# A change to a kernel

A Trainium2 kernel in Tile for eight cores. Each change is traced through the code before it is run; then its result is given, and at the end why.

## The inputs

From the reference program:

~~~python
kernel_name = 'mk_macaron_d1_jaxref_r8_1e8380'
~~~

The reference program's inputs, by name, type and shape, before any split over the cores:

~~~text
L0_attn_x: bfloat16 [32, 256, 128]
L0_attn_in_w1: bfloat16 [512, 128]
L0_attn_conv_w1: bfloat16 [256, 1, 4]
L0_attn_conv_b1: bfloat16 [256]
L0_attn_xp_w1: bfloat16 [40, 256]
L0_attn_dtp_w1: bfloat16 [256, 8]
L0_attn_dtp_b1: bfloat16 [256]
L0_attn_A_log1: bfloat16 [256, 16]
L0_attn_Dvec1: bfloat16 [256]
L0_attn_out_w1: bfloat16 [128, 256]
L0_attn_in_w2: bfloat16 [512, 128]
L0_attn_conv_w2: bfloat16 [256, 1, 4]
L0_attn_conv_b2: bfloat16 [256]
L0_attn_xp_w2: bfloat16 [40, 256]
L0_attn_dtp_w2: bfloat16 [256, 8]
L0_attn_dtp_b2: bfloat16 [256]
L0_attn_A_log2: bfloat16 [256, 16]
L0_attn_Dvec2: bfloat16 [256]
L0_attn_out_w2: bfloat16 [128, 256]
L0_ffn_gate_w: bfloat16 [8, 128]
L0_ffn_wg: bfloat16 [8, 512, 128]
L0_ffn_wu: bfloat16 [8, 512, 128]
L0_ffn_wd: bfloat16 [8, 128, 512]
~~~

## The kernel

This version passes the check below.

~~~python
import numpy as np
from concourse import mybir
import concourse.bass as bass
AF = mybir.ActivationFunctionType
ALU = mybir.AluOpType
AX = mybir.AxisListType
BF = mybir.dt.bfloat16
F32 = mybir.dt.float32
NB, L, H = 4, 256, 128
E, I = 8, 512
DI, NS, K = 256, 16, 4
P = 128
def input_shard_spec():
    return {"L0_attn_x": (("core_a", "core_b", "hbm"), None, None)}
def kernel(tc, ins, outs):
    nc = tc.nc
    V, S, G, T = nc.vector, nc.scalar, nc.gpsimd, nc.tensor
    x_in = ins["L0_attn_x"]
    out = outs[0]
    ident_d = nc.inline_tensor(np.eye(P, dtype=np.float32), name="ident_c")
    anti_d = nc.inline_tensor(np.ascontiguousarray(np.eye(P, dtype=np.float32)[::-1]), name="anti_c")
    from contextlib import ExitStack
    es = ExitStack()
    cp = es.enter_context(tc.sbuf_pool(name="const", bufs=1))
    wp = es.enter_context(tc.sbuf_pool(name="work", bufs=2))
    pp = es.enter_context(tc.psum_pool(name="ps", bufs=1))
    dp = es.enter_context(tc.tile_pool(name="dram", bufs=2, space=bass.MemoryType.DRAM))
    def psum(tag, shape, dt=F32, bufs=None):
        return pp.tile(shape, dt, name=tag, tag=tag, bufs=bufs)
    identf = cp.tile([P, P], F32, name="identf")
    antif = cp.tile([P, P], F32, name="antif")
    ident = cp.tile([P, P], BF, name="ident")
    anti = cp.tile([P, P], BF, name="anti")
    nc.sync.dma_start(out=identf[:], in_=ident_d[:, :])
    nc.scalar.dma_start(out=antif[:], in_=anti_d[:, :])
    V.tensor_copy(ident[:], identf[:])
    V.tensor_copy(anti[:], antif[:])
    ebase = cp.tile([P, 2, 8], F32, name="ebase")
    V.memset(ebase[:], float(np.e))
    ones1 = cp.tile([P, 1], F32, name="ones1")
    V.memset(ones1[:], 1.0)
    mhalf = cp.tile([P, 2], F32, name="mhalf")
    V.memset(mhalf[:], -0.5)
    x_sb = []
    for b in range(NB):
        xb = cp.tile([P, 2, H], BF, name=f"xb{b}")
        xf = cp.tile([P, 2, H], F32, name=f"xf{b}")
        nc.sync.dma_start(out=xb[:], in_=x_in[b].rearrange("(k p) h -> p k h", p=P))
        V.tensor_copy(xf[:], xb[:])
        x_sb.append(xf)
    gate_n = cp.tile([E, H], BF, name="gate_n")
    nc.sync.dma_start(out=gate_n[:], in_=ins["L0_ffn_gate_w"][:, :])
    gateT = cp.tile([H, E], BF, name="gateT")
    tp = psum("mm", [P, 1024], BF, 2)
    T.transpose(tp[:, :E], gate_n[:], ident[:E, :E])
    V.tensor_copy(gateT[:], tp[:, :E])
    wgT = cp.tile([H, E, I], BF, name="wgT")
    wuT = cp.tile([H, E, I], BF, name="wuT")
    wdT = cp.tile([P, E, 4, H], BF, name="wdT")
    def load_expert(e):
        wgn = wp.tile([P, 4, H], BF, name="wgn", bufs=3)
        wun = wp.tile([P, 4, H], BF, name="wun", bufs=3)
        wdn = wp.tile([H, I], BF, name="wdn", bufs=3)
        nc.sync.dma_start(out=wgn[:], in_=ins["L0_ffn_wg"][e].rearrange("(p c) h -> p c h", c=4))
        nc.scalar.dma_start(out=wun[:], in_=ins["L0_ffn_wu"][e].rearrange("(p c) h -> p c h", c=4))
        nc.sync.dma_start(out=wdn[:], in_=ins["L0_ffn_wd"][e])
        t1 = psum("mm", [P, 1024], BF, 2)
        for c in range(4):
            T.transpose(t1[:, c * P:(c + 1) * P], wgn[:, c], ident[:])
        for c in range(4):
            T.transpose(t1[:, 512 + c * P:512 + (c + 1) * P], wun[:, c], ident[:])
        V.tensor_copy(wgT[:, e], t1[:, :512])
        S.copy(wuT[:, e], t1[:, 512:])
        t2 = psum("mm", [P, 1024], BF, 2)
        wv = wdn[:].rearrange("h (p c) -> h c p", c=4)
        for c in range(4):
            T.transpose(t2[:, c * P:(c + 1) * P], wv[:, c], ident[:])
        V.tensor_copy(wdT[:, e], t2[:, :512].rearrange("p (c h) -> p c h", c=4))
    M = []
    def load_mamba(s):
        m = {}
        inw = wp.tile([P, 4, H], BF, name="inw")
        nc.sync.dma_start(out=inw[:], in_=ins["L0_attn_in_w" + s].rearrange("(c p) h -> p c h", p=P))
        small = wp.tile([P, 2, 31], BF, name="small")
        for (nm, lo, w) in (("conv_w", 0, 4), ("conv_b", 4, 1), ("dtp_w", 5, 8), ("dtp_b", 13, 1),
                            ("A_log", 14, 16), ("Dvec", 30, 1)):
            a = ins["L0_attn_" + nm + s]
            src = a.rearrange("(c p) -> p c", p=P).unsqueeze(2) if len(a.shape) == 1 else (
                a.rearrange("(c p) o k -> p c (o k)", p=P) if len(a.shape) == 3 else a.rearrange("(c p) k -> p c k", p=P))
            nc.scalar.dma_start(out=small[:, :, lo:lo + w], in_=src, allow_slow_non_contiguous=True)
        smf = cp.tile([P, 2, 31], F32, name="smf" + s)
        V.tensor_copy(smf[:], small[:])
        m["sm"] = smf
        A = cp.tile([P, 2, NS], F32, name="A" + s)
        S.activation(A[:], smf[:, :, 14:30], AF.Exp)
        V.tensor_scalar(A[:], A[:], -1.0, None, ALU.mult)
        m["A"] = A
        xpn = wp.tile([40, DI], BF, name="xpn")
        nc.sync.dma_start(out=xpn[:], in_=ins["L0_attn_xp_w" + s][:, :])
        ouw = wp.tile([P, DI], BF, name="ouw")
        nc.sync.dma_start(out=ouw[:], in_=ins["L0_attn_out_w" + s][:, :])
        cw = wp.tile([P, 2, 4, H], BF, name="cw")
        for h in range(2):
            for k in range(4):
                V.tensor_scalar(cw[:, h, k], inw[:, h], smf[:, h, k:k + 1], None, ALU.mult)
        xiT = cp.tile([H, 2, 4, P], BF, name="xiT" + s)
        t1 = psum("mm", [P, 1024], BF, 2)
        for h in range(2):
            for k in range(4):
                T.transpose(t1[:, (h * 4 + k) * P:(h * 4 + k + 1) * P], cw[:, h, k], ident[:])
        S.copy(xiT[:].rearrange("p a b c -> p (a b c)"), t1[:])
        zT = cp.tile([H, 2, P], BF, name="zT" + s)
        outT = cp.tile([P, 2, H], BF, name="outT" + s)
        xpT = cp.tile([P, 2, 40], BF, name="xpT" + s)
        dtT = wp.tile([8, 2, P], BF, name="dtT")
        t2 = psum("mm", [P, 1024], BF, 2)
        for h in range(2):
            T.transpose(t2[:, h * P:(h + 1) * P], inw[:, 2 + h], ident[:])
            T.transpose(t2[:, 256 + h * P:256 + (h + 1) * P], ouw[:, h * P:(h + 1) * P], ident[:])
            T.transpose(t2[:, 512 + h * 40:512 + (h + 1) * 40], xpn[:, h * P:(h + 1) * P], ident[:40, :40])
            T.transpose(t2[:8, 640 + h * P:640 + (h + 1) * P], small[:, h, 5:13], ident[:])
        V.tensor_copy(zT[:].rearrange("p a b -> p (a b)"), t2[:, :256])
        V.tensor_copy(outT[:].rearrange("p a b -> p (a b)"), t2[:, 256:512])
        V.tensor_copy(xpT[:].rearrange("p a b -> p (a b)"), t2[:, 512:592])
        V.tensor_copy(dtT[:].rearrange("p a b -> p (a b)"), t2[:8, 640:896])
        t3 = psum("mm", [P, 512], F32, 2)
        for h in range(2):
            T.matmul(t3[:, h * 256:(h + 1) * 256], xpn[:8, h * P:(h + 1) * P], dtT[:].rearrange("p a b -> p (a b)"),
                     start=True, stop=True)
        wdt = cp.tile([P, 2, DI], BF, name="wdt" + s)
        V.tensor_copy(wdt[:].rearrange("p a b -> p (a b)"), t3[:])
        dD = cp.tile([P, 2, P], BF, name="dD" + s)
        for h in range(2):
            V.tensor_scalar(dD[:, h], ident[:], smf[:, h, 30:31], None, ALU.mult)
        m.update(xiT=xiT, zT=zT, outT=outT, xpT=xpT, wdt=wdt, dD=dD)
        M.append(m)
    def layernorm(b):
        xf = x_sb[b]
        st = wp.tile([P, 2, 6], F32, name="st", bufs=4)
        mv = wp.tile([P, 2, 2], F32, name="mv", bufs=4)
        rs = wp.tile([P, 2], F32, name="rs", bufs=4)
        xn = wp.tile([P, 2, H], BF, name="xn", bufs=4)
        for k in range(2):
            V.bn_stats(st[:, k], xf[:, k])
            V.bn_aggr(mv[:, k], st[:, k])
        V.tensor_scalar(rs[:], mv[:, :, 1], 1e-5, None, ALU.add)
        G.tensor_tensor(rs[:], rs[:], mhalf[:], ALU.pow)
        for k in range(2):
            V.tensor_scalar(xn[:, k], xf[:, k], mv[:, k, 0:1], rs[:, k:k + 1], ALU.subtract, ALU.mult)
        return xn
    def moe(b):
        xn = layernorm(b)
        tx = psum("mm", [P, 1024], BF, 2)
        for k in range(2):
            T.transpose(tx[:, k * P:(k + 1) * P], xn[:, k], ident[:])
        xnT = wp.tile([H, 2 * P], BF, name="xnT", bufs=3)
        S.copy(xnT[:], tx[:, :256])
        lg_ps = psum("mm", [P, 512], F32, 2)
        for k in range(2):
            T.matmul(lg_ps[:, k * 8:(k + 1) * 8], xnT[:, k * P:(k + 1) * P], gateT[:], start=True, stop=True)
        lg = wp.tile([P, 2, 8], F32, name="lg", bufs=3)
        V.tensor_copy(lg[:].rearrange("p a b -> p (a b)"), lg_ps[:, :16])
        srt = wp.tile([P, 2, 8], F32, name="srt", bufs=3)
        for k in range(2):
            V.max(srt[:, k], lg[:, k])
        d = wp.tile([P, 2, 8], F32, name="d", bufs=3)
        V.tensor_tensor(d[:], lg[:], srt[:, :, 0:1].broadcast_to([P, 2, 8]), ALU.subtract)
        G.tensor_tensor(d[:], ebase[:], d[:], ALU.pow)
        msk = wp.tile([P, 2, 8], F32, name="msk", bufs=3)
        V.tensor_tensor(msk[:], lg[:], srt[:, :, 1:2].broadcast_to([P, 2, 8]), ALU.is_ge)
        V.tensor_tensor(d[:], d[:], msk[:], ALU.mult)
        sm = wp.tile([P, 2], F32, name="sm", bufs=3)
        V.reduce_sum(sm[:], d[:], axis=AX.X)
        V.reciprocal(sm[:], sm[:])
        V.tensor_scalar(sm[:], sm[:], 0.5, None, ALU.mult)
        w = wp.tile([P, 2, 8], BF, name="w", bufs=3)
        V.tensor_tensor(w[:], d[:], sm[:].unsqueeze(2).broadcast_to([P, 2, 8]), ALU.mult)
        wt_ps = psum("mm", [P, 1024], BF, 2)
        for k in range(2):
            T.transpose(wt_ps[:8, k * P:(k + 1) * P], w[:, k], ident[:])
        wt = wp.tile([8, 256], BF, name="wt", bufs=3)
        V.tensor_copy(wt[:], wt_ps[:8, :256])
        wt_d = dp.tile([8, 256], BF, name="wt_d")
        nc.sync.dma_start(out=wt_d[:], in_=wt[:])
        wrep = wp.tile([P, 8, 256], BF, name="wrep", bufs=2)
        nc.sync.dma_start(out=wrep[:], in_=wt_d[:].unsqueeze(0).broadcast_to([P, 8, 256]))
        xw = wp.tile([H, 8, 256], BF, name="xw", bufs=2)
        V.tensor_tensor(xw[:], wrep[:], xnT[:].unsqueeze(1).broadcast_to([P, 8, 256]), ALU.mult)
        acc = psum("acc", [P, 2, H], F32, 1)
        yield
        for e in range(E):
            for cp2 in range(2):
                g = psum("g", [P, 2, 256], F32, 2)
                u = psum("u", [P, 2, 256], F32, 2)
                for c in range(2):
                    ic = cp2 * 2 + c
                    T.matmul(g[:, c], wgT[:, e, ic * P:(ic + 1) * P], xnT[:], start=True, stop=True)
                for c in range(2):
                    ic = cp2 * 2 + c
                    T.matmul(u[:, c], wuT[:, e, ic * P:(ic + 1) * P], xw[:, e], start=True, stop=True)
                sg = wp.tile([P, 2, 256], BF, name="sg", bufs=4)
                S.activation(sg[:], g[:], AF.Silu)
                hd = wp.tile([P, 2, 256], BF, name="hd", bufs=4)
                V.tensor_tensor(hd[:], sg[:], u[:], ALU.mult)
                for c in range(2):
                    ic = cp2 * 2 + c
                    for k in range(2):
                        T.matmul(acc[:, k], hd[:, c, k * P:(k + 1) * P], wdT[:, e, ic],
                                 start=(e == 0 and ic == 0 and k == 0), stop=(e == E - 1 and ic == 3), skip_group_check=True)
                yield
        V.tensor_tensor(x_sb[b][:], x_sb[b][:], acc[:], ALU.add)
        yield
    def mamba(b):
        xn = layernorm(b)
        yield
        for r in range(2):
            m = M[r]
            sm = m["sm"]
            tx = psum("mm", [P, 512], F32, 2)
            for k in range(2):
                if r == 0:
                    T.matmul(tx[:, k * P:(k + 1) * P], xn[:, k], ident[:], start=True, stop=True)
                else:
                    T.matmul(tx[:, k * P:(k + 1) * P], xn[:, 1 - k], anti[:], start=True, stop=True)
            xT = wp.tile([H, 4 + L], BF, name="xT", bufs=2)
            G.memset(xT[:, :4], 0.0)
            S.copy(xT[:, 4:], tx[:, :256])
            xc_ps = psum("mm", [P, 2, 256], F32, 2)
            for h in range(2):
                for k in range(4):
                    T.matmul(xc_ps[:, h], m["xiT"][:, h, k], xT[:, 1 + k:1 + k + L], start=(k == 0), stop=(k == 3))
            xc = wp.tile([P, 2, L], BF, name="xc", bufs=2)
            for h in range(2):
                S.activation(xc[:, h], xc_ps[:, h], AF.Silu, bias=sm[:, h, 4:5])
            z_ps = psum("mm", [P, 2, 256], F32, 2)
            for h in range(2):
                T.matmul(z_ps[:, h], m["zT"][:, h], xT[:, 4:], start=True, stop=True)
            sz = wp.tile([P, 2, L], BF, name="sz", bufs=2)
            S.activation(sz[:], z_ps[:], AF.Silu)
            bc_ps = psum("mm", [P, 512], F32, 2)
            for h in range(2):
                T.matmul(bc_ps[:32, :256], m["xpT"][:, h, 8:40], xc[:, h], start=(h == 0), stop=(h == 1))
            bc = wp.tile([32, L], BF, name="bc", bufs=2)
            V.tensor_copy(bc[:], bc_ps[:32, :256])
            bc_d = dp.tile([32, L], BF, name="bc_d")
            nc.sync.dma_start(out=bc_d[:], in_=bc[:])
            bcr = wp.tile([P, 32, L], BF, name="bcr", bufs=2)
            nc.sync.dma_start(out=bcr[:], in_=bc_d[:].unsqueeze(0).broadcast_to([P, 32, L]))
            dl_ps = psum("mm", [P, 2, 256], F32, 2)
            for h in range(2):
                for kk in range(2):
                    T.matmul(dl_ps[:, h], m["wdt"][:, kk, h * P:(h + 1) * P], xc[:, kk], start=(kk == 0), stop=(kk == 1))
            lo = wp.tile([P, 2, L], F32, name="lo", bufs=2)
            for h in range(2):
                V.tensor_scalar(lo[:, h], dl_ps[:, h], sm[:, h, 13:14], 30.0, ALU.add, ALU.min)
            S.activation(lo[:], lo[:], AF.Exp)
            S.activation(lo[:], lo[:], AF.Ln, bias=ones1[:])
            dl = wp.tile([P, 2, L], F32, name="dl", bufs=2)
            for h in range(2):
                V.scalar_tensor_tensor(dl[:, h], dl_ps[:, h], sm[:, h, 13:14], lo[:, h], ALU.add, ALU.max)
            du = wp.tile([P, 2, L], BF, name="du", bufs=2)
            V.tensor_tensor(du[:], dl[:], xc[:], ALU.mult)
            y_ps = psum("y", [P, 2, 256], F32, 1)
            for h in range(2):
                T.matmul(y_ps[:, h], m["dD"][:, h], xc[:, h], start=(h == 0), stop=False, skip_group_check=True)
            yg = wp.tile([P, 2, L], BF, name="yg", bufs=2)
            yield
            for h in range(2):
                for q in range(4):
                    n0 = q * 4
                    a = wp.tile([P, 4, L], F32, name="a", bufs=4)
                    for n in range(4):
                        S.activation(a[:, n], dl[:, h], AF.Exp, scale=m["A"][:, h, n0 + n:n0 + n + 1])
                    G.memset(a[:, :, 0:1], 0.0)
                    db = wp.tile([P, 4, L], BF, name="db", bufs=3)
                    (V if q < 3 else G).tensor_tensor(db[:], bcr[:, n0:n0 + 4], du[:, h].unsqueeze(1).broadcast_to([P, 4, L]), ALU.mult)
                    hs = wp.tile([P, 4, L], BF, name="hs", bufs=3)
                    V.tensor_tensor_scan(hs[:].rearrange("p a b -> p (a b)"), a[:].rearrange("p a b -> p (a b)"),
                                         db[:].rearrange("p a b -> p (a b)"), 0.0, ALU.mult, ALU.add)
                    hc = wp.tile([P, 4, L], BF, name="hc", bufs=3)
                    G.tensor_tensor(hc[:], hs[:], bcr[:, 16 + n0:16 + n0 + 4], ALU.mult)
                    for n in range(4):
                        T.matmul(y_ps[:, h], ident[:], hc[:, n], start=False, stop=(q == 3 and n == 3), skip_group_check=True)
                    yield
            V.tensor_tensor(yg[:], y_ps[:], sz[:], ALU.mult)
            o_ps = psum("mm", [P, 2, H], F32, 2)
            for k in range(2):
                for h in range(2):
                    T.matmul(o_ps[:, k], yg[:, h, k * P:(k + 1) * P], m["outT"][:, h], start=(h == 0), stop=(h == 1))
            V.tensor_tensor(x_sb[b][:], x_sb[b][:], o_ps[:], ALU.add)
            yield
    def finish(b):
        mine = cp.tile([P, 2, H], BF, name=f"mine{b}")
        V.tensor_copy(mine[:], x_sb[b][:])
        every = wp.tile([P, 8, 2 * H], BF, name="every", bufs=1)
        with tc.collective(replica_groups=[list(range(8))], shared_outs=[every[:]], sems=1) as cc:
            (recv,) = cc.sems
            cc.remote_dma_broadcast_einops(every[:], mine[:].rearrange("p a b -> p (a b)"), remote_sem=recv,
                                           repeat="R p f -> S p R f")
            cc.wait_inc(recv, 16, acquire=[every[:]])
        ov = out.rearrange("(r b) (k p) h -> b k p r h", b=NB, p=P)
        ev = every[:].rearrange("p r (k h) -> k p r h", k=2)
        for k in range(2):
            nc.sync.dma_start(out=ov[b, k], in_=ev[k])
    def run(*gens):
        live = [[g, w] for g, w in gens]
        while live:
            for it in list(live):
                for _ in range(it[1]):
                    try:
                        next(it[0])
                    except StopIteration:
                        live.remove(it)
                        break
    m0 = moe(0)
    next(m0)
    for e in range(E):
        load_expert(e)
        next(m0)
        next(m0)
    for _ in m0:
        pass
    load_mamba("1")
    load_mamba("2")
    for b in range(NB):
        def moes():
            if b + 1 < NB:
                yield from moe(b + 1)
            if b > 0:
                yield from moe(b - 1)
        run((mamba(b), 1), (moes(), 2 if 0 < b < NB - 1 else 1))
    run((moe(NB - 1), 1))
    for b in range(NB):
        finish(b)
    es.close()
~~~

## The check

Each version is built for the chip and then run in the instruction-level simulator with its race detector on. The run must end, and the outputs must be finite and agree with the reference within bounds. A version can fail by a data race, a semaphore race, a deadlock, NaN or inf, wrong values, a read of memory that it has not written, or a refusal by the build. The simulator fills memory that was never written with NaN and refuses most reads of bytes that still belong to an earlier tile. Tile gives a tile its slot at its first write; tiles of one tag take their slots in the order in which the code first writes them, while other ready work may be reordered; a deadlock over slots is found when the kernel is built.

## Change 1, to the kernel above

~~~diff
--- before.py
+++ after.py
@@ -23,10 +23,11 @@
     es = ExitStack()
     cp = es.enter_context(tc.sbuf_pool(name="const", bufs=1))
     wp = es.enter_context(tc.sbuf_pool(name="work", bufs=2))
-    pp = es.enter_context(tc.psum_pool(name="ps", bufs=1))
+    pp = es.enter_context(tc.psum_pool(name="ps", bufs=2))
     dp = es.enter_context(tc.tile_pool(name="dram", bufs=2, space=bass.MemoryType.DRAM))
-    def psum(tag, shape, dt=F32, bufs=None):
-        return pp.tile(shape, dt, name=tag, tag=tag, bufs=bufs)
+    ph = {}
+    def psum(shape, dt=F32):
+        return pp.tile(shape, dt, name="mm", tag="mm")
     identf = cp.tile([P, P], F32, name="identf")
     antif = cp.tile([P, P], F32, name="antif")
     ident = cp.tile([P, P], BF, name="ident")
@@ -35,7 +36,7 @@
     nc.scalar.dma_start(out=antif[:], in_=anti_d[:, :])
     V.tensor_copy(ident[:], identf[:])
     V.tensor_copy(anti[:], antif[:])
-    ebase = cp.tile([P, 2, 8], F32, name="ebase")
+    ebase = cp.tile([P, 4, 8], F32, name="ebase")
     V.memset(ebase[:], float(np.e))
     ones1 = cp.tile([P, 1], F32, name="ones1")
     V.memset(ones1[:], 1.0)
@@ -45,33 +46,33 @@
     for b in range(NB):
         xb = cp.tile([P, 2, H], BF, name=f"xb{b}")
         xf = cp.tile([P, 2, H], F32, name=f"xf{b}")
-        nc.sync.dma_start(out=xb[:], in_=x_in[b].rearrange("(k p) h -> p k h", p=P))
+        nc.sync.dma_start(out=xb[:], in_=x_in[b].rearrange("(p k) h -> p k h", k=2))
         V.tensor_copy(xf[:], xb[:])
         x_sb.append(xf)
     gate_n = cp.tile([E, H], BF, name="gate_n")
     nc.sync.dma_start(out=gate_n[:], in_=ins["L0_ffn_gate_w"][:, :])
     gateT = cp.tile([H, E], BF, name="gateT")
-    tp = psum("mm", [P, 1024], BF, 2)
+    tp = psum([P, 1024], BF)
     T.transpose(tp[:, :E], gate_n[:], ident[:E, :E])
     V.tensor_copy(gateT[:], tp[:, :E])
     wgT = cp.tile([H, E, I], BF, name="wgT")
     wuT = cp.tile([H, E, I], BF, name="wuT")
     wdT = cp.tile([P, E, 4, H], BF, name="wdT")
     def load_expert(e):
-        wgn = wp.tile([P, 4, H], BF, name="wgn", bufs=3)
-        wun = wp.tile([P, 4, H], BF, name="wun", bufs=3)
-        wdn = wp.tile([H, I], BF, name="wdn", bufs=3)
+        wgn = ph['w'].tile([P, 4, H], BF, name="wgn", bufs=3)
+        wun = ph['w'].tile([P, 4, H], BF, name="wun", bufs=3)
+        wdn = ph['w'].tile([H, I], BF, name="wdn", bufs=3)
         nc.sync.dma_start(out=wgn[:], in_=ins["L0_ffn_wg"][e].rearrange("(p c) h -> p c h", c=4))
         nc.scalar.dma_start(out=wun[:], in_=ins["L0_ffn_wu"][e].rearrange("(p c) h -> p c h", c=4))
         nc.sync.dma_start(out=wdn[:], in_=ins["L0_ffn_wd"][e])
-        t1 = psum("mm", [P, 1024], BF, 2)
+        t1 = psum([P, 1024], BF)
         for c in range(4):
             T.transpose(t1[:, c * P:(c + 1) * P], wgn[:, c], ident[:])
         for c in range(4):
             T.transpose(t1[:, 512 + c * P:512 + (c + 1) * P], wun[:, c], ident[:])
         V.tensor_copy(wgT[:, e], t1[:, :512])
         S.copy(wuT[:, e], t1[:, 512:])
-        t2 = psum("mm", [P, 1024], BF, 2)
+        t2 = psum([P, 1024], BF)
         wv = wdn[:].rearrange("h (p c) -> h c p", c=4)
         for c in range(4):
             T.transpose(t2[:, c * P:(c + 1) * P], wv[:, c], ident[:])
@@ -104,7 +105,7 @@
             for k in range(4):
                 V.tensor_scalar(cw[:, h, k], inw[:, h], smf[:, h, k:k + 1], None, ALU.mult)
         xiT = cp.tile([H, 2, 4, P], BF, name="xiT" + s)
-        t1 = psum("mm", [P, 1024], BF, 2)
+        t1 = psum([P, 1024], BF)
         for h in range(2):
             for k in range(4):
                 T.transpose(t1[:, (h * 4 + k) * P:(h * 4 + k + 1) * P], cw[:, h, k], ident[:])
@@ -113,7 +114,7 @@
         outT = cp.tile([P, 2, H], BF, name="outT" + s)
         xpT = cp.tile([P, 2, 40], BF, name="xpT" + s)
         dtT = wp.tile([8, 2, P], BF, name="dtT")
-        t2 = psum("mm", [P, 1024], BF, 2)
+        t2 = psum([P, 1024], BF)
         for h in range(2):
             T.transpose(t2[:, h * P:(h + 1) * P], inw[:, 2 + h], ident[:])
             T.transpose(t2[:, 256 + h * P:256 + (h + 1) * P], ouw[:, h * P:(h + 1) * P], ident[:])
@@ -123,7 +124,7 @@
         V.tensor_copy(outT[:].rearrange("p a b -> p (a b)"), t2[:, 256:512])
         V.tensor_copy(xpT[:].rearrange("p a b -> p (a b)"), t2[:, 512:592])
         V.tensor_copy(dtT[:].rearrange("p a b -> p (a b)"), t2[:8, 640:896])
-        t3 = psum("mm", [P, 512], F32, 2)
+        t3 = psum([P, 512])
         for h in range(2):
             T.matmul(t3[:, h * 256:(h + 1) * 256], xpn[:8, h * P:(h + 1) * P], dtT[:].rearrange("p a b -> p (a b)"),
                      start=True, stop=True)
@@ -148,188 +149,249 @@
         for k in range(2):
             V.tensor_scalar(xn[:, k], xf[:, k], mv[:, k, 0:1], rs[:, k:k + 1], ALU.subtract, ALU.mult)
         return xn
-    def moe(b):
-        xn = layernorm(b)
-        tx = psum("mm", [P, 1024], BF, 2)
-        for k in range(2):
-            T.transpose(tx[:, k * P:(k + 1) * P], xn[:, k], ident[:])
-        xnT = wp.tile([H, 2 * P], BF, name="xnT", bufs=3)
-        S.copy(xnT[:], tx[:, :256])
-        lg_ps = psum("mm", [P, 512], F32, 2)
-        for k in range(2):
-            T.matmul(lg_ps[:, k * 8:(k + 1) * 8], xnT[:, k * P:(k + 1) * P], gateT[:], start=True, stop=True)
-        lg = wp.tile([P, 2, 8], F32, name="lg", bufs=3)
-        V.tensor_copy(lg[:].rearrange("p a b -> p (a b)"), lg_ps[:, :16])
-        srt = wp.tile([P, 2, 8], F32, name="srt", bufs=3)
-        for k in range(2):
+    def route(p):
+        xnT = wp.tile([H, 4, P], BF, name="xnT", bufs=2)
+        tx = psum([P, 1024], BF)
+        for i in range(2):
+            xn = layernorm(2 * p + i)
+            for k in range(2):
+                T.transpose(tx[:, (2 * i + k) * P:(2 * i + k + 1) * P], xn[:, k], ident[:])
+        S.copy(xnT[:].rearrange("p a b -> p (a b)"), tx[:, :512])
+        lg_ps = psum([P, 512])
+        for k in range(4):
+            T.matmul(lg_ps[:, k * 8:(k + 1) * 8], xnT[:, k], gateT[:], start=True, stop=True)
+        sh = [P, 4, 8]
+        lg = wp.tile(sh, F32, name="lg")
+        V.tensor_copy(lg[:].rearrange("p a b -> p (a b)"), lg_ps[:, :32])
+        srt = wp.tile(sh, F32, name="srt")
+        for k in range(4):
             V.max(srt[:, k], lg[:, k])
-        d = wp.tile([P, 2, 8], F32, name="d", bufs=3)
-        V.tensor_tensor(d[:], lg[:], srt[:, :, 0:1].broadcast_to([P, 2, 8]), ALU.subtract)
+        d = wp.tile(sh, F32, name="d")
+        V.tensor_tensor(d[:], lg[:], srt[:, :, 0:1].broadcast_to(sh), ALU.subtract)
         G.tensor_tensor(d[:], ebase[:], d[:], ALU.pow)
-        msk = wp.tile([P, 2, 8], F32, name="msk", bufs=3)
-        V.tensor_tensor(msk[:], lg[:], srt[:, :, 1:2].broadcast_to([P, 2, 8]), ALU.is_ge)
+        msk = wp.tile(sh, F32, name="msk")
+        V.tensor_tensor(msk[:], lg[:], srt[:, :, 1:2].broadcast_to(sh), ALU.is_ge)
         V.tensor_tensor(d[:], d[:], msk[:], ALU.mult)
-        sm = wp.tile([P, 2], F32, name="sm", bufs=3)
+        sm = wp.tile([P, 4], F32, name="sm")
         V.reduce_sum(sm[:], d[:], axis=AX.X)
+        V.tensor_scalar(sm[:], sm[:], 2.0, None, ALU.mult)
         V.reciprocal(sm[:], sm[:])
-        V.tensor_scalar(sm[:], sm[:], 0.5, None, ALU.mult)
-        w = wp.tile([P, 2, 8], BF, name="w", bufs=3)
-        V.tensor_tensor(w[:], d[:], sm[:].unsqueeze(2).broadcast_to([P, 2, 8]), ALU.mult)
-        wt_ps = psum("mm", [P, 1024], BF, 2)
-        for k in range(2):
+        w = wp.tile(sh, BF, name="w")
+        V.tensor_tensor(w[:], d[:], sm[:].unsqueeze(2).broadcast_to(sh), ALU.mult)
+        wt_ps = psum([P, 1024], BF)
+        for k in range(4):
             T.transpose(wt_ps[:8, k * P:(k + 1) * P], w[:, k], ident[:])
-        wt = wp.tile([8, 256], BF, name="wt", bufs=3)
-        V.tensor_copy(wt[:], wt_ps[:8, :256])
-        wt_d = dp.tile([8, 256], BF, name="wt_d")
+        wt = wp.tile([8, 512], BF, name="wt")
+        V.tensor_copy(wt[:], wt_ps[:8, :512])
+        wt_d = dp.tile([8, 512], BF, name="wt_d")
         nc.sync.dma_start(out=wt_d[:], in_=wt[:])
-        wrep = wp.tile([P, 8, 256], BF, name="wrep", bufs=2)
-        nc.sync.dma_start(out=wrep[:], in_=wt_d[:].unsqueeze(0).broadcast_to([P, 8, 256]))
-        xw = wp.tile([H, 8, 256], BF, name="xw", bufs=2)
-        V.tensor_tensor(xw[:], wrep[:], xnT[:].unsqueeze(1).broadcast_to([P, 8, 256]), ALU.mult)
-        acc = psum("acc", [P, 2, H], F32, 1)
+        wrep = ph['w'].tile([P, 8, 512], BF, name="wrep", bufs=1)
+        nc.sync.dma_start(out=wrep[:], in_=wt_d[:].unsqueeze(0).broadcast_to([P, 8, 512]))
+        xw = ph['w'].tile([H, 8, 512], BF, name="xw", bufs=2)
+        xv = xnT[:].rearrange("p a b -> p (a b)")
+        V.tensor_tensor(xw[:], wrep[:], xv.unsqueeze(1).broadcast_to([P, 8, 512]), ALU.mult)
+        return xv, xw
+    def moe(p, mp, rt):
+        xv, xw = rt
+        acc = mp.tile([P, 4, H], F32, name="acc", bufs=2)
+        for e in range(E):
+            for ic in range(4):
+                g = mp.tile([P, 512], F32, name="g", bufs=2)
+                u = mp.tile([P, 512], F32, name="u", bufs=2)
+                T.matmul(g[:], wgT[:, e, ic * P:(ic + 1) * P], xv, start=True, stop=True)
+                T.matmul(u[:], wuT[:, e, ic * P:(ic + 1) * P], xw[:, e], start=True, stop=True)
+                sg = ph['w'].tile([P, 512], BF, name="sg", bufs=3)
+                S.activation(sg[:], g[:], AF.Silu)
+                hd = ph['w'].tile([P, 512], BF, name="hd", bufs=3)
+                V.tensor_tensor(hd[:], sg[:], u[:], ALU.mult)
+                for k in range(4):
+                    T.matmul(acc[:, k], hd[:, k * P:(k + 1) * P], wdT[:, e, ic],
+                             start=(e == 0 and ic == 0 and k == 0), stop=(e == E - 1 and ic == 3),
+                             skip_group_check=True)
+                yield
+        for i in range(2):
+            xb = x_sb[2 * p + i]
+            V.tensor_tensor(xb[:], xb[:], acc[:, 2 * i:2 * i + 2], ALU.add)
         yield
-        for e in range(E):
-            for cp2 in range(2):
-                g = psum("g", [P, 2, 256], F32, 2)
-                u = psum("u", [P, 2, 256], F32, 2)
-                for c in range(2):
-                    ic = cp2 * 2 + c
-                    T.matmul(g[:, c], wgT[:, e, ic * P:(ic + 1) * P], xnT[:], start=True, stop=True)
-                for c in range(2):
-                    ic = cp2 * 2 + c
-                    T.matmul(u[:, c], wuT[:, e, ic * P:(ic + 1) * P], xw[:, e], start=True, stop=True)
-                sg = wp.tile([P, 2, 256], BF, name="sg", bufs=4)
-                S.activation(sg[:], g[:], AF.Silu)
-                hd = wp.tile([P, 2, 256], BF, name="hd", bufs=4)
-                V.tensor_tensor(hd[:], sg[:], u[:], ALU.mult)
-                for c in range(2):
-                    ic = cp2 * 2 + c
-                    for k in range(2):
-                        T.matmul(acc[:, k], hd[:, c, k * P:(k + 1) * P], wdT[:, e, ic],
-                                 start=(e == 0 and ic == 0 and k == 0), stop=(e == E - 1 and ic == 3), skip_group_check=True)
-                yield
-        V.tensor_tensor(x_sb[b][:], x_sb[b][:], acc[:], ALU.add)
-        yield
-    def mamba(b):
-        xn = layernorm(b)
+    D = []
+    for r in range(2):
+        D.append(dict(
+            xc=cp.tile([P, 2, 2, 512], BF, name=f"xc{r}"), sz=cp.tile([P, 2, 2, 512], BF, name=f"sz{r}"),
+            dl=cp.tile([P, 2, 2, 512], F32, name=f"dl{r}"), ds=cp.tile([P, 2, 512], F32, name=f"ds{r}"),
+            du=cp.tile([P, 2, 2, 512], BF, name=f"du{r}"), cbu=cp.tile([P, 2, 512], BF, name=f"cbu{r}"),
+            bc=dp.tile([32, 2, 512], BF, name=f"bc{r}", bufs=1)))
+    ones16 = cp.tile([16, P], BF, name="ones16")
+    V.memset(ones16[:], 1.0)
+    def pre(p):
+        c0 = p * 256
+        xns = [layernorm(2 * p + i) for i in range(2)]
         yield
         for r in range(2):
-            m = M[r]
+            m, d = M[r], D[r]
             sm = m["sm"]
-            tx = psum("mm", [P, 512], F32, 2)
-            for k in range(2):
-                if r == 0:
-                    T.matmul(tx[:, k * P:(k + 1) * P], xn[:, k], ident[:], start=True, stop=True)
-                else:
-                    T.matmul(tx[:, k * P:(k + 1) * P], xn[:, 1 - k], anti[:], start=True, stop=True)
-            xT = wp.tile([H, 4 + L], BF, name="xT", bufs=2)
-            G.memset(xT[:, :4], 0.0)
-            S.copy(xT[:, 4:], tx[:, :256])
-            xc_ps = psum("mm", [P, 2, 256], F32, 2)
+            tx = psum([P, 2, 2, P])
+            for i in range(2):
+                for k in range(2):
+                    T.matmul(tx[:, k, i], xns[i][:, k if r == 0 else 1 - k], ident[:] if r == 0 else anti[:],
+                             start=True, stop=True)
+            xT = wp.tile([H, 2, 2, 2 + P], BF, name="xT")
+            G.memset(xT[:, :, :, 0:2], 0.0)
+            S.copy(xT[:, :, :, 2:], tx[:])
+            yield
             for h in range(2):
-                for k in range(4):
-                    T.matmul(xc_ps[:, h], m["xiT"][:, h, k], xT[:, 1 + k:1 + k + L], start=(k == 0), stop=(k == 3))
-            xc = wp.tile([P, 2, L], BF, name="xc", bufs=2)
-            for h in range(2):
-                S.activation(xc[:, h], xc_ps[:, h], AF.Silu, bias=sm[:, h, 4:5])
-            z_ps = psum("mm", [P, 2, 256], F32, 2)
-            for h in range(2):
-                T.matmul(z_ps[:, h], m["zT"][:, h], xT[:, 4:], start=True, stop=True)
-            sz = wp.tile([P, 2, L], BF, name="sz", bufs=2)
-            S.activation(sz[:], z_ps[:], AF.Silu)
-            bc_ps = psum("mm", [P, 512], F32, 2)
-            for h in range(2):
-                T.matmul(bc_ps[:32, :256], m["xpT"][:, h, 8:40], xc[:, h], start=(h == 0), stop=(h == 1))
-            bc = wp.tile([32, L], BF, name="bc", bufs=2)
-            V.tensor_copy(bc[:], bc_ps[:32, :256])
-            bc_d = dp.tile([32, L], BF, name="bc_d")
-            nc.sync.dma_start(out=bc_d[:], in_=bc[:])
-            bcr = wp.tile([P, 32, L], BF, name="bcr", bufs=2)
-            nc.sync.dma_start(out=bcr[:], in_=bc_d[:].unsqueeze(0).broadcast_to([P, 32, L]))
-            dl_ps = psum("mm", [P, 2, 256], F32, 2)
-            for h in range(2):
-                for kk in range(2):
-                    T.matmul(dl_ps[:, h], m["wdt"][:, kk, h * P:(h + 1) * P], xc[:, kk], start=(kk == 0), stop=(kk == 1))
-            lo = wp.tile([P, 2, L], F32, name="lo", bufs=2)
-            for h in range(2):
-                V.tensor_scalar(lo[:, h], dl_ps[:, h], sm[:, h, 13:14], 30.0, ALU.add, ALU.min)
+                xc_ps = psum([P, 2, 2, P])
+                for q in range(2):
+                    for tap in range(4):
+                        o = q - 3 + tap
+                        T.matmul(xc_ps[:, q], m["xiT"][:, h, tap], xT[:, o % 2, :, 2 + o // 2:2 + o // 2 + P],
+                                 start=(tap == 0), stop=(tap == 3))
+                S.activation(d["xc"][:, h, :, c0:c0 + 256], xc_ps[:].rearrange("p a b c -> p a (b c)"), AF.Silu,
+                             bias=sm[:, h, 4:5])
+                z_ps = psum([P, 2, 2, P])
+                for q in range(2):
+                    T.matmul(z_ps[:, q], m["zT"][:, h], xT[:, q, :, 2:], start=True, stop=True)
+                S.activation(d["sz"][:, h, :, c0:c0 + 256], z_ps[:].rearrange("p a b c -> p a (b c)"), AF.Silu)
+                yield
+            xs = [d["xc"][:, kk, :, c0:c0 + 256] for kk in range(2)]
+            bc_ps = psum([P, 2, 256])
+            for kk in range(2):
+                T.matmul(bc_ps[:32], m["xpT"][:, kk, 8:40], xs[kk], start=(kk == 0), stop=(kk == 1))
+            bc = wp.tile([32, 2, 256], BF, name="bc")
+            S.copy(bc[:], bc_ps[:32])
+            nc.sync.dma_start(out=d["bc"][:, :, c0:c0 + 256], in_=bc[:])
+            c_ps = psum([P, 512])
+            for kk in range(2):
+                T.matmul(c_ps[:16, :256], m["xpT"][:, kk, 24:40], d["xc"][:, kk, 0, c0:c0 + 256],
+                         start=(kk == 0), stop=(kk == 1))
+            cb = wp.tile([16, 256], BF, name="cb")
+            V.tensor_tensor(cb[:], bc[:16, 0], c_ps[:16, :256], ALU.mult)
+            yield
+            cb_ps = psum([P, 512])
+            T.matmul(cb_ps[:, :256], ones16[:], cb[:], start=True, stop=True)
+            cbr = wp.tile([P, 256], BF, name="cbr", bufs=4)
+            S.copy(cbr[:], cb_ps[:, :256])
+            d[f"cbr{p}"] = cbr
+            yield
+    def gates(p, r):
+        c0 = p * 256
+        m, d = M[r], D[r]
+        sm = m["sm"]
+        for h in range(2):
+            dl_ps = psum([P, 2, 256])
+            for kk in range(2):
+                T.matmul(dl_ps[:], m["wdt"][:, kk, h * P:(h + 1) * P], d["xc"][:, kk, :, c0:c0 + 256],
+                         start=(kk == 0), stop=(kk == 1))
+            lo = wp.tile([P, 2, 256], F32, name="lo")
+            V.tensor_scalar(lo[:], dl_ps[:], sm[:, h, 13:14], 30.0, ALU.add, ALU.min)
             S.activation(lo[:], lo[:], AF.Exp)
             S.activation(lo[:], lo[:], AF.Ln, bias=ones1[:])
-            dl = wp.tile([P, 2, L], F32, name="dl", bufs=2)
-            for h in range(2):
-                V.scalar_tensor_tensor(dl[:, h], dl_ps[:, h], sm[:, h, 13:14], lo[:, h], ALU.add, ALU.max)
-            du = wp.tile([P, 2, L], BF, name="du", bufs=2)
-            V.tensor_tensor(du[:], dl[:], xc[:], ALU.mult)
-            y_ps = psum("y", [P, 2, 256], F32, 1)
-            for h in range(2):
-                T.matmul(y_ps[:, h], m["dD"][:, h], xc[:, h], start=(h == 0), stop=False, skip_group_check=True)
-            yg = wp.tile([P, 2, L], BF, name="yg", bufs=2)
-            yield
-            for h in range(2):
-                for q in range(4):
-                    n0 = q * 4
-                    a = wp.tile([P, 4, L], F32, name="a", bufs=4)
-                    for n in range(4):
-                        S.activation(a[:, n], dl[:, h], AF.Exp, scale=m["A"][:, h, n0 + n:n0 + n + 1])
-                    G.memset(a[:, :, 0:1], 0.0)
-                    db = wp.tile([P, 4, L], BF, name="db", bufs=3)
-                    (V if q < 3 else G).tensor_tensor(db[:], bcr[:, n0:n0 + 4], du[:, h].unsqueeze(1).broadcast_to([P, 4, L]), ALU.mult)
-                    hs = wp.tile([P, 4, L], BF, name="hs", bufs=3)
-                    V.tensor_tensor_scan(hs[:].rearrange("p a b -> p (a b)"), a[:].rearrange("p a b -> p (a b)"),
-                                         db[:].rearrange("p a b -> p (a b)"), 0.0, ALU.mult, ALU.add)
-                    hc = wp.tile([P, 4, L], BF, name="hc", bufs=3)
-                    G.tensor_tensor(hc[:], hs[:], bcr[:, 16 + n0:16 + n0 + 4], ALU.mult)
-                    for n in range(4):
-                        T.matmul(y_ps[:, h], ident[:], hc[:, n], start=False, stop=(q == 3 and n == 3), skip_group_check=True)
-                    yield
-            V.tensor_tensor(yg[:], y_ps[:], sz[:], ALU.mult)
-            o_ps = psum("mm", [P, 2, H], F32, 2)
-            for k in range(2):
-                for h in range(2):
-                    T.matmul(o_ps[:, k], yg[:, h, k * P:(k + 1) * P], m["outT"][:, h], start=(h == 0), stop=(h == 1))
-            V.tensor_tensor(x_sb[b][:], x_sb[b][:], o_ps[:], ALU.add)
-            yield
+            dl = d["dl"][:, h, :, c0:c0 + 256]
+            V.scalar_tensor_tensor(dl, dl_ps[:], sm[:, h, 13:14], lo[:], ALU.add, ALU.max)
+            V.tensor_tensor(d["du"][:, h, :, c0:c0 + 256], dl, d["xc"][:, h, :, c0:c0 + 256], ALU.mult)
+            G.tensor_tensor(d["ds"][:, h, c0:c0 + 256], d["dl"][:, h, 0, c0:c0 + 256], d["dl"][:, h, 1, c0:c0 + 256],
+                            ALU.add)
+            G.tensor_tensor(d["cbu"][:, h, c0:c0 + 256], d["du"][:, h, 0, c0:c0 + 256], d[f"cbr{p}"][:], ALU.mult)
+    def core(r, sp):
+        m, d = M[r], D[r]
+        A = m["A"]
+        ygs = []
+        for h in range(2):
+            y_ps = sp.tile([P, 2, 512], F32, name="y", bufs=1)
+            T.matmul(y_ps[:, 0], m["dD"][:, h], d["xc"][:, h, 0], start=True, stop=False)
+            T.matmul(y_ps[:, 1], m["dD"][:, h], d["xc"][:, h, 1], start=True, stop=False)
+            T.matmul(y_ps[:, 0], ident[:], d["cbu"][:, h], start=False, stop=False)
+            for q in range(8):
+                n0 = 2 * q
+                br = ph['w'].tile([P, 2, 2, 512], BF, name="br", bufs=3)
+                cr = ph['w'].tile([P, 2, 2, 512], BF, name="cr", bufs=3)
+                nc.sync.dma_start(out=br[:], in_=d["bc"][n0:n0 + 2].unsqueeze(0).broadcast_to([P, 2, 2, 512]))
+                nc.sync.dma_start(out=cr[:, :, 1], in_=d["bc"][16 + n0:18 + n0, 1].unsqueeze(0).broadcast_to([P, 2, 512]))
+                nc.sync.dma_start(out=cr[:, :, 0, 0:511],
+                                  in_=d["bc"][16 + n0:18 + n0, 0, 1:512].unsqueeze(0).broadcast_to([P, 2, 511]))
+                pd = ph['w'].tile([P, 2, 512], F32, name="pd", bufs=3)
+                ao = ph['w'].tile([P, 2, 512], BF, name="ao", bufs=3)
+                ae = ph['w'].tile([P, 2, 512], BF, name="ae", bufs=3)
+                for n in range(2):
+                    sc = A[:, h, n0 + n:n0 + n + 1]
+                    S.activation(ao[:, n], d["dl"][:, h, 1], AF.Exp, scale=sc)
+                    S.activation(pd[:, n], d["ds"][:, h], AF.Exp, scale=sc)
+                    S.activation(ae[:, n, 0:511], d["dl"][:, h, 0, 1:512], AF.Exp, scale=sc)
+                G.memset(pd[:].rearrange("p n (b j) -> p n b j", b=NB)[:, :, :, 0:1], 0.0)
+                G.memset(ae[:].rearrange("p n (b j) -> p n b j", b=NB)[:, :, :, 127:128], 0.0)
+                z = ph['w'].tile([P, 2, 2, 512], BF, name="z", bufs=2)
+                V.tensor_tensor(z[:], br[:], d["du"][:, h].unsqueeze(1).broadcast_to([P, 2, 2, 512]), ALU.mult)
+                v = ph['w'].tile([P, 2, 512], BF, name="v", bufs=2)
+                V.tensor_tensor(v[:], ao[:], z[:, :, 0], ALU.mult)
+                db = sp.tile([P, 2, 512], F32, name="db", bufs=2)
+                for n in range(2):
+                    T.matmul(db[:, n], ident[:], z[:, n, 1], start=True, stop=False)
+                    T.matmul(db[:, n], ident[:], v[:, n], start=False, stop=True)
+                hs = ph['w'].tile([P, 2, 512], BF, name="hs", bufs=3)
+                V.tensor_tensor_scan(hs[:].rearrange("p a b -> p (a b)"), pd[:].rearrange("p a b -> p (a b)"),
+                                     db[:].rearrange("p a b -> p (a b)"), 0.0, ALU.mult, ALU.add)
+                to = ph['w'].tile([P, 2, 512], BF, name="to", bufs=3)
+                t1 = ph['w'].tile([P, 2, 512], BF, name="t1", bufs=2)
+                te = ph['w'].tile([P, 2, 512], BF, name="te", bufs=3)
+                G.tensor_tensor(to[:], hs[:], cr[:, :, 1], ALU.mult)
+                V.tensor_tensor(t1[:], hs[:], ae[:], ALU.mult)
+                G.tensor_tensor(te[:, :, 0:511], t1[:, :, 0:511], cr[:, :, 0, 0:511], ALU.mult)
+                for n in range(2):
+                    last = q == 7 and n == 1
+                    T.matmul(y_ps[:, 1], ident[:], to[:, n], start=False, stop=last)
+                    T.matmul(y_ps[:, 0, 1:512], ident[:], te[:, n, 0:511], start=False, stop=last, skip_group_check=True)
+            yg = ph['w'].tile([P, 2, 512], BF, name="yg", bufs=3)
+            V.tensor_tensor(yg[:], y_ps[:], d["sz"][:, h], ALU.mult)
+            ygs.append(yg)
+        for p in range(2):
+            o_ps = psum([P, 4, H])
+            for i in range(2):
+                for k in range(2):
+                    for h in range(2):
+                        c = (2 * p + i) * P
+                        T.matmul(o_ps[:, 2 * i + k], ygs[h][:, k, c:c + P], m["outT"][:, h], start=(h == 0), stop=(h == 1))
+            for i in range(2):
+                xb = x_sb[2 * p + i]
+                V.tensor_tensor(xb[:], xb[:], o_ps[:, 2 * i:2 * i + 2], ALU.add)
     def finish(b):
-        mine = cp.tile([P, 2, H], BF, name=f"mine{b}")
-        V.tensor_copy(mine[:], x_sb[b][:])
+        mine = cp.tile([P, 2 * H], BF, name=f"mine{b}")
+        V.tensor_copy(mine[:], x_sb[b][:].rearrange("p a b -> p (a b)"))
         every = wp.tile([P, 8, 2 * H], BF, name="every", bufs=1)
         with tc.collective(replica_groups=[list(range(8))], shared_outs=[every[:]], sems=1) as cc:
             (recv,) = cc.sems
-            cc.remote_dma_broadcast_einops(every[:], mine[:].rearrange("p a b -> p (a b)"), remote_sem=recv,
-                                           repeat="R p f -> S p R f")
+            cc.remote_dma_broadcast_einops(every[:], mine[:], remote_sem=recv, repeat="R p f -> S p R f")
             cc.wait_inc(recv, 16, acquire=[every[:]])
-        ov = out.rearrange("(r b) (k p) h -> b k p r h", b=NB, p=P)
-        ev = every[:].rearrange("p r (k h) -> k p r h", k=2)
-        for k in range(2):
-            nc.sync.dma_start(out=ov[b, k], in_=ev[k])
-    def run(*gens):
-        live = [[g, w] for g, w in gens]
+        ov = out.rearrange("(r b) (p k) h -> b p r (k h)", b=NB, k=2)
+        nc.sync.dma_start(out=ov[b], in_=every[:])
+    def drain(*gens):
+        live = list(gens)
         while live:
-            for it in list(live):
-                for _ in range(it[1]):
-                    try:
-                        next(it[0])
-                    except StopIteration:
-                        live.remove(it)
-                        break
-    m0 = moe(0)
-    next(m0)
-    for e in range(E):
-        load_expert(e)
-        next(m0)
-        next(m0)
-    for _ in m0:
-        pass
-    load_mamba("1")
-    load_mamba("2")
-    for b in range(NB):
-        def moes():
-            if b + 1 < NB:
-                yield from moe(b + 1)
-            if b > 0:
-                yield from moe(b - 1)
-        run((mamba(b), 1), (moes(), 2 if 0 < b < NB - 1 else 1))
-    run((moe(NB - 1), 1))
-    for b in range(NB):
-        finish(b)
+            for g in list(live):
+                try:
+                    next(g)
+                except StopIteration:
+                    live.remove(g)
+    with tc.psum_pool(name="moe1", bufs=2) as mp, tc.sbuf_pool(name="moe1s", bufs=2) as ph["w"]:
+        rt = [route(0)]
+        m0 = moe(0, mp, rt[0])
+        for e in range(E):
+            load_expert(e)
+            for _ in range(4):
+                next(m0)
+        rt.append(route(1))
+        drain(m0)
+        load_mamba("1")
+        load_mamba("2")
+        drain(moe(1, mp, rt[1]), pre(0))
+    drain(pre(1))
+    with tc.psum_pool(name="ssm", bufs=1, reuse_waits="tile") as sp, tc.sbuf_pool(name="ssms", bufs=2, reuse_waits="tile") as ph["w"]:
+        for r in range(2):
+            for p in range(2):
+                gates(p, r)
+        for r in range(2):
+            core(r, sp)
+    with tc.psum_pool(name="moe2", bufs=2, reuse_waits="tile") as mp, tc.sbuf_pool(name="moe2s", bufs=2, reuse_waits="tile") as ph["w"]:
+        for p in range(2):
+            drain(moe(p, mp, route(p)))
+            for i in range(2):
+                finish(2 * p + i)
     es.close()
~~~

### Trace

1. Hunks in order.
 - PSUM pool: `ps` has the single tag "mm", now with `bufs=2`.
 - `ebase` grows to four columns of 8.
 - Input is read as `(p k)`, so slice k holds tokens of parity k.
 - Expert loads go to a phase pool `ph['w']`.
 - `route`/`moe` work on pairs of batches (512 columns).
 - `D` holds per-direction buffers and DRAM tiles `bc0`, `bc1`.
 - `pre`, `gates` and `core` replace `mamba` with a parity-split scan.
 - `finish` stores as `(p k)`.
 - The driver opens the phase pools moe1, ssm and moe2.

2. PSUM banks. In moe1, `acc` [P,4,128] F32 is 2 KiB, one bank, times 2. `g` and `u` take 2 each, and mm takes 2: eight in all. In ssm, `y` [P,2,512] F32 is two banks, `db` is two banks times 2, and mm is 2: eight. In moe2 it is again eight. PSUM closes exactly at 8.

3. Is the token order kept? For r=0, `tx[:, k, i]` column p is token 2p+k. For r=1, reversed position 2p+k is token 2(127-p)+(1-k), which is `xns[i][:, 1-k]` against `anti`. The old code adds the reversed output unreversed, and `o_ps[:, 2*i+k]` from `ygs[h][:, k, c:c+P]` does the same at row 2p+k. The store `(p k) h -> b p r (k h)` matches the load.

4. Convolution: `o = q - 3 + tap` runs over -3..1.
 - q=0, tap=0: o=-3, parity 1, start 2-2=0, columns 0..127 of 130. Column j holds index j-2, token 2(j-2)+1 = 2j-3, as wanted.
 - q=0, tap=3: o=0, parity 0, start 2.
 - q=1, tap=3: o=1, parity 1, start 2, end 130.
 `G.memset(xT[:, :, :, 0:2], 0.0)` covers the two pad columns for each batch and parity. The two q groups in one bank run one after the other, so the second `start` clears bits of a finished group only; the Trainium skill's PSUM page says bits are cleared, not data. Closed.

5. B·C term. `bc_ps[:32]` rows 0..15 are B and 16..31 are C. `c_ps[:16]` uses rows 24:40 of `xpT`, which is C, at partition 0. `cb` therefore multiplies partitions 0..15 with 0..15, one SBUF and one PSUM operand. The K=16 matmul with `ones16` sums over states and replicates over 128 rows. `cbr` has four instances (two r, two p) and `bufs=4`; all are held until `gates`, so no slot wait arises.

6. Recurrence, pairing even token j with odd token j. Odd state: h[j] = a1·a0·h[j-1] + a1·db0 + db1. `pd` = exp(A·(dl0+dl1)) with `ds` from GpSimd; `v = ao*z[:, :, 0]`; `db` sums `z[:, n, 1]` and `v` in its own bank for each n. `pd` is zeroed at j=0 of each 128-column batch, so the 1024-long scan restarts at 0, 128, ..., and at 512 where n changes. `tensor_tensor_scan` has one PSUM input, which is allowed. Values agree with the old recurrence.

7. Even output: y0[j] = D·x + du0·ΣBC + Σ C0[j]·a0[j]·h[j-1]. `ae[:, n, 0:511]` reads dl0 at 1:512 and `cr[:, :, 0, 0:511]` reads C at 1:512; `te` goes to `y_ps[:, 0, 1:512]`. Is column 511 read unwritten? `ae` 511 is memset, as `127:128` of b=3 is 511. `cr` 511 is never read because `te` stops at 511, and `te` 511 is never read. At 127, 255 and 383 `ae` is zero, which cuts the batch edge. Closed.

8. Accumulation flags. `y_ps[:, 0]` and `y_ps[:, 1]` are separate banks, each with one `start=True` over 512 columns. The last `te` matmul carries the `stop` flag over 1:512 with `skip_group_check=True`; column 0 gets its value from the earlier matmuls. The PSUM page states `last_mm` has no observable effect. In `moe`, only k=0 starts the `acc` bank; k=1..3 find clear bits and overwrite.

9. Router and MoE. Columns order (i,k,p), `acc[:, 2*i+k]` matches `x_sb[2*p+i]`. Doubling and then taking the reciprocal equals half the reciprocal. `xnT` and `xw` have two slots for two live routes in moe1. `load_expert(e)` precedes the four steps that use expert e. Each step writes hd before acc reads it.

10. Slot cycles. mm tiles are each consumed before the second later allocation: `dl_ps` by scan gates, `tx` before `lg_ps`. `y` has one slot; head 1's first write waits for head 0's `yg` read, which depends on earlier instructions only. `yg` has 3 slots and two are held for a direction. No cycle.

11. DRAM `bc`: `pre(0)` and `pre(1)` write columns 0..255 and 256..511, and `core` reads all 512 after both; Tile orders tile accesses. `every` has one slot as before, and `finish` sits after each `moe` of the moe2 phase with the same wait and acquire.

12. SBUF in the ssm phase, bytes per partition.
 - Const: identities 1536, small 192, x 6144, gate 288, experts 24576, mamba 2×5152, `D` 2×26624, ones16 256, mine 2048: 98592.
 - Work: 32768 including `every` 4096.
 - ssms: br, cr, pd 36864; ao, ae 12288; z 8192; v 4096; hs, to, te, yg 24576; t1 4096: 90112.
 - Total 221472, or 216.3 KiB.
 The chip has 229376. The SBUF page gives about 208 KiB (212992) once the 16 KiB scratch for SWDGE descriptor rings is taken. Is it taken here? Every plain DMA is issued from `nc.sync` or `nc.scalar`, which need no such ring; the printed lines do not show the carveout's setting. If charged in full, the sum is 8480 over, and 2336 over even without `mine` and `every`. This stays open and is the main doubt.

13. Weighing. Arithmetic, indexing, banks and slots close. The riskiest new access is the shifted `te` path, closed by `127:128` in the memset of `ae`. An open item is the space sum, which fits the physical 224 KiB but not 208 KiB. The forecast is a pass by a narrow margin, with a space refusal as the alternative.

Verdict before the run: it passes the check (chance of passing: 56 in 100).

### Result

The version was refused by the build.

~~~text
ValueError: Not enough space for pool "ssms" with 88 kb per partition, max_allocated=0 in MemoryType.SB. There was 79.5625 kb per partition left
Pool allocated at kernel.py:423
~~~

## Why change 1 failed

Another version passed the same check. Against the failing version (the hunks that bear on the fault; 2 others are left out):

~~~diff
--- before.py
+++ after.py
@@ -80,9 +80,9 @@
     M = []
     def load_mamba(s):
         m = {}
-        inw = wp.tile([P, 4, H], BF, name="inw")
+        inw = ph['w'].tile([P, 4, H], BF, name="inw")
         nc.sync.dma_start(out=inw[:], in_=ins["L0_attn_in_w" + s].rearrange("(c p) h -> p c h", p=P))
-        small = wp.tile([P, 2, 31], BF, name="small")
+        small = ph['w'].tile([P, 2, 31], BF, name="small")
         for (nm, lo, w) in (("conv_w", 0, 4), ("conv_b", 4, 1), ("dtp_w", 5, 8), ("dtp_b", 13, 1),
                             ("A_log", 14, 16), ("Dvec", 30, 1)):
             a = ins["L0_attn_" + nm + s]
@@ -96,11 +96,11 @@
         S.activation(A[:], smf[:, :, 14:30], AF.Exp)
         V.tensor_scalar(A[:], A[:], -1.0, None, ALU.mult)
         m["A"] = A
-        xpn = wp.tile([40, DI], BF, name="xpn")
+        xpn = ph['w'].tile([40, DI], BF, name="xpn")
         nc.sync.dma_start(out=xpn[:], in_=ins["L0_attn_xp_w" + s][:, :])
-        ouw = wp.tile([P, DI], BF, name="ouw")
+        ouw = ph['w'].tile([P, DI], BF, name="ouw")
         nc.sync.dma_start(out=ouw[:], in_=ins["L0_attn_out_w" + s][:, :])
-        cw = wp.tile([P, 2, 4, H], BF, name="cw")
+        cw = ph['w'].tile([P, 2, 4, H], BF, name="cw")
         for h in range(2):
             for k in range(4):
                 V.tensor_scalar(cw[:, h, k], inw[:, h], smf[:, h, k:k + 1], None, ALU.mult)
@@ -113,7 +113,7 @@
         zT = cp.tile([H, 2, P], BF, name="zT" + s)
         outT = cp.tile([P, 2, H], BF, name="outT" + s)
         xpT = cp.tile([P, 2, 40], BF, name="xpT" + s)
-        dtT = wp.tile([8, 2, P], BF, name="dtT")
+        dtT = ph['w'].tile([8, 2, P], BF, name="dtT")
         t2 = psum([P, 1024], BF)
         for h in range(2):
             T.transpose(t2[:, h * P:(h + 1) * P], inw[:, 2 + h], ident[:])
@@ -355,7 +355,7 @@
     def finish(b):
         mine = cp.tile([P, 2 * H], BF, name=f"mine{b}")
         V.tensor_copy(mine[:], x_sb[b][:].rearrange("p a b -> p (a b)"))
-        every = wp.tile([P, 8, 2 * H], BF, name="every", bufs=1)
+        every = ph['w'].tile([P, 8, 2 * H], BF, name="every", bufs=1)
         with tc.collective(replica_groups=[list(range(8))], shared_outs=[every[:]], sems=1) as cc:
             (recv,) = cc.sems
             cc.remote_dma_broadcast_einops(every[:], mine[:], remote_sem=recv, repeat="R p f -> S p R f")
~~~

The message refuses the pool `ssms`: it needs 88 KiB (90112 bytes) per partition and 79.5625 KiB (81472 bytes) are left, so it is 8640 bytes short. When it opens, `moe1s` is closed but `const` and `work` stay open for the whole kernel. They hold `const` tiles of about 96 KiB, with 53248 bytes in the `D` buffers alone. In `work` lie scratch tiles that `core` never touches: `inw`, `small`, `xpn`, `ouw`, `cw` and `dtT` with two slots each, 9464 bytes before padding, and `every`, 4096 bytes.

The rule is the SBUF page's size table: 224 KiB less 16 KiB of DMA-descriptor scratch, about 208 KiB. The trace's 98592 + 32768 from 212992 leaves 81632, within 160 bytes of the message; the printed text does not explain those 160 bytes, since the trace's sums already round small tiles up to 32 bytes. So the message fits a 208 KiB limit, though it does not print one.

The repair moves those seven tiles to `ph['w']`. The six then live in `moe1s`, open when `load_mamba` runs, and `every` in `moe2s`, open when `finish` runs. Neither is open beside `ssms`. About 13560 bytes freed exceeds 8640, so this cures the shortage: each tile is used only while its phase pool is open.

On a chip. The build refuses this version, so no program exists and nothing reaches a chip.

The trace in hindsight. Step 12 did the right sum and then declined to apply it. It reached 221472 bytes, cited 212992 as usable, and asked "Is it taken here?" because the plain DMAs go out on `nc.sync` and `nc.scalar`. It assumed without support that the scratch might be released when no plain DMA uses SWDGE. The SBUF page's accounting subtracts 16 KiB with no such condition. Step 13 then ranked a sum that was over the limit below a pass.

The lines that open `ssms`, `const` and `work`, with the tile shapes, showed the shortage: 8480 bytes over by step 12's own total, against 8640 in the message. Step 12 also noted the sum stayed 2336 over with `mine` and `every` removed, so no doubt about those tiles could have saved it. The total for `ssms`, 90112, was exact. Step 2's bank count is not contradicted by the message.

To carry over. When a change adds a large phase pool beside pools that stay open for the whole kernel, sum all pools open at that moment against about 208 KiB per partition. Take the 16 KiB of descriptor scratch off even if the plain DMAs are issued from `nc.sync` and `nc.scalar`.
